# A change to a kernel

A Trainium2 kernel in raw Bass. Each change is traced through the code before it is run; then its result is given, and at the end why.

## The inputs

From the reference program:

~~~python
kernel_name = 'mk_gnn_preln_d4_gnn_r64_3d1b52'
~~~

The reference program's inputs, by name, type and shape:

~~~text
x: float32 [100000, 64]
src: int32 [50000]
dst: int32 [50000]
edge_attr_64: float32 [50000, 64]
L0_gnn_W3: float32 [128, 64]
L0_gnn_b3: float32 [128]
L0_gnn_W4: float32 [64, 128]
L0_gnn_b4: float32 [64]
L1_gnn_W: float32 [64, 64]
L1_gnn_b: float32 [64]
L1_gnn_eps: float32 []
L2_gnn_attn_w: float32 [1, 128]
L2_gnn_temp: float32 [9]
~~~

## The kernel

This version passes the check below. Parts that the changes do not touch are left out, as marked.

~~~python
_N, _E, _D = 100000, 50000, 64
def _build(nc, x, src, dst, edge_attr, W3, b3, W4, b4, W1, b1, eps, attn_w, temp, out):
    import math
    from contextlib import ExitStack
    import concourse.bass as bass
    from concourse import mybir
    f32, f16, i32 = mybir.dt.float32, mybir.dt.float16, mybir.dt.int32
    ALU = mybir.AluOpType
    ACT = mybir.ActivationFunctionType
    AXX = mybir.AxisListType.X
    ds = bass.ds
    P = 128
    N, E, D = _N, _E, _D
    HID = W3.shape[0]
    CH = 14
    NCH = 28
    COLS = CH * NCH
# ... lines 18 to 22 left out
    XC = COLS + 2
# ... lines 24 to 32 left out
    BIG = 1 << 22
# ... lines 34 to 37 left out
    K3 = 10
    logs = [math.log(2.0 + i) for i in range(1, K3 + 2)]
    mix = [v / sum(logs) for v in logs]
    ctx = ExitStack()
    with ctx:
        def sb(name, shape, dt=f32):
            return ctx.enter_context(nc.sbuf_tensor(name, shape, dt))
        def sem(name):
            return ctx.enter_context(nc.semaphore(name))
# ... lines 47 to 63 left out
        X = sb("X", [P, XC, D])
        colS = sb("colS", [P, COLS])
        mx = sb("mx", [P, COLS])
        dst_gat = sb("dst_gat", [P, COLS], i32)
        eidx = sb("eidx", [P, COLS], i32)
        dst_out = sb("dst_out", [P, COLS], i32)
        idxA = sb("idxA", [P, COLS], i32)
        idxC = sb("idxC", [P, COLS], i32)
# ... lines 72 to 78 left out
        after = sb("after", [P, COLS])
# ... lines 80 to 94 left out
        p512 = sb("p512", [P, 1], i32)
        fr = sb("fr", [P, 8])
        fidx = sb("fidx", [P, 8], i32)
        F_DST, F_SEAT, F_TAB, F_SEAT_W, F_TAB_W, F_OUT, F_TSEAT, F_TTAB = range(8)
        WI = sb("WI", [1, 16], i32)
        WB = sb("WB", [P, 16])
        wcol = sb("wcol", [P, 1])
        offs = sb("offs", [P, 1])
        shortI = sb("shortI", [1, 1], i32)
        allcT = sb("allcT", [P, P])
        c0T = sb("c0T", [P, P])
        noendT = sb("noendT", [1, P])
        ident = sb("ident", [P, P])
        w3 = sb("w3", [P, 2, D])
        w4 = sb("w4", [D, HID])
        w1 = sb("w1", [D, 2, D])
        w3T = sb("w3T", [P, HID])
        w4T = sb("w4T", [HID, D])
        w1T = sb("w1T", [P, D])
        w1Te = sb("w1Te", [P, D])
        b3c = sb("b3c", [HID, 1])
        b4b = sb("b4b", [P, D])
        b1b = sb("b1b", [P, D])
        eps1 = sb("eps1", [P, 1])
        attn = sb("attn", [P, 2 * D])
        tempb = sb("tempb", [P, K2 + 1])
        mixb = sb("mixb", [P, K3 + 1])
        wk = sb("wk", [P, 1])
        lneps = sb("lneps", [P, 1])
        zrow = sb("zrow", [1, AW])
        G = sb("G", [P, 2, CH, AW])
        idxs = sb("idxs", [P, 2, CH], i32)
        look = sb("look", [P, 2, CH])
        vals = sb("vals", [P, 2, CH])
        pair = sb("pair", [P, 2, CH, 2])
        xin = sb("xin", [P, 2, CH, D])
        own = xin
        SL = 2 * CH * D
        shared = sb("shared", [P, 2 * SL + 4 * P])
        assert CH * P == SL
        U = shared[0:HID, 0:SL].rearrange("p (h q n) -> p h q n", h=2, q=CH // 2)
        ea = shared[:, SL:2 * SL].rearrange("p (s j f) -> p s j f", s=2, j=CH)
        DT = shared[:, 2 * SL:2 * SL + 2 * P].rearrange("p (a b) -> p a b", a=2)
        ET = shared[:, 2 * SL + 2 * P:2 * SL + 4 * P].rearrange("p (a b) -> p a b", a=2)
        carry = sb("carry", [P, AW])
        agg = sb("agg", [P, CH, D])
        xm = sb("xm", [P, CH, D])
        st = sb("st", [P, CH, 6])
        lnw = sb("lnw", [P, 6, CH])
        rowsA = sb("rowsA", [P, CH, D])
        rowsB = sb("rowsB", [P, CH, D])
        rowsC = sb("rowsC", [P, CH, D])
        rowsD = sb("rowsD", [P, CH, AW])
        rowsE = sb("rowsE", [P, CH, D])
        hT = sb("hT", [P, CH // 2, P])
        chn = sb("chn", [P, 4, CH])
        sm = sb("sm", [P, 8, CH])
        ms = sb("ms", [P, CH + 1])
        dif = sb("dif", [P, 2 * CH])
# ... lines 154 to 159 stand in the diff
        MF = sb("MF", [P, P + 1])
        mrep = sb("mrep", [P, AW])
        row = sb("row", [1, 2, P + 1])
        fm = sb("fm", [P, 8])
        flat = X[:, :, :].rearrange("p a b -> p (a b)")
        assert 64 * COLS <= FC * D
        def early(k, n=1):
            return flat[:, k * COLS:(k + n) * COLS]
        dst0, next0, prev0, src0 = (early(k).bitcast(i32) for k in range(4))
        cont0, goes0, place0, after0, hm, tm, HT, clsadd, at0 = (early(k) for k in range(4, 13))
        placeI, end0, hi0, lo0 = (early(k).bitcast(i32) for k in range(13, 17))
        found = early(17, 2).rearrange("p (a b) -> p a b", b=2)
        live1, qs, live, depth, flags, got, pos = (early(k) for k in range(19, 26))
        pays, steps_of = [early(26), early(27)], [early(28).bitcast(i32), early(29).bitcast(i32)]
        bit = early(30).bitcast(i32)
        list1, dist1, listI = early(31), early(32).bitcast(i32), early(33).bitcast(i32)
        key, code, keys = early(34).bitcast(i32), early(35), [early(36), early(37)]
        sorted_key = early(38)
        clsP, dstP = early(39), early(40)
        hot = flat[:, 41 * COLS:41 * COLS + 4544].bitcast(f16)
        iota16 = hot[:, 0:LOB]
        NHOT = 7
        hot_lo = hot[:, LOB:(1 + NHOT) * LOB].rearrange("p (a b) -> p a b", a=NHOT)
        hot_hi = hot[:, (1 + NHOT) * LOB:(1 + NHOT) * LOB + NHOT * P].rearrange("p (a b) -> p a b", a=NHOT)
        iotaN = flat[:, 53 * COLS:53 * COLS + LOB].bitcast(i32)
        smap = flat[:, 56 * COLS:56 * COLS + LOB]
        lookN = flat[:, FC * D - 2 * LOB:FC * D].rearrange("p (a b) -> p a b", b=2)
        row_ac = [rowsA, rowsC]
        row_be = [rowsB, rowsE]
        row_d = [rowsD, G[:, 0, :, :]]
        xout = ea
        TR = ctx.enter_context(nc.psum_tensor("TR", [P, 1024], f32))
        HP = ctx.enter_context(nc.psum_tensor("HP", [P, 4, 512], f32))
        TR1 = ctx.enter_context(nc.psum_tensor("TR1", [P, 1024], f32))
        MI = HP[:, 3, :]
        HI = HP[:, 0:2, :]
        iotas = sem("iotas")
        cleared = sem("cleared")
        loaded = sem("loaded")
        weightsT = sem("weightsT")
        wcopied = sem("wcopied")
        dve_step = sem("dve_step")
        pool_step = sem("pool_step")
        map_cleared = sem("map_cleared")
        map_init = sem("map_init")
        ends_ready = sem("ends_ready")
        seated = [sem("seated0"), sem("seated1")]
        map_loaded = sem("map_loaded")
# ... lines 208 to 214 left out
        flags_stored = sem("flags_stored")
        counts_stored = sem("counts_stored")
        counts_loaded = sem("counts_loaded")
        short_ready = sem("short_ready")
        looked = [sem("looked0"), sem("looked1")]
        look_done = sem("look_done")
        widths_ready = sem("widths_ready")
        widths_stored = sem("widths_stored")
        widths_loaded = sem("widths_loaded")
        widest_ready = sem("widest_ready")
        widest_stored = sem("widest_stored")
        widest_loaded = sem("widest_loaded")
        order_ready = sem("order_ready")
        x_gathered = sem("x_gathered")
        gathered = [sem("gathered0"), sem("gathered1")]
        gathered3 = [sem("gathered3_0"), sem("gathered3_1")]
        used = [sem("used0"), sem("used1")]
        raw_ready = sem("raw_ready")
        raw_stored = [sem("raw_stored0"), sem("raw_stored1")]
        own_loaded = [sem("own_loaded0"), sem("own_loaded1")]
        attr_gathered = [sem("attr_gathered0"), sem("attr_gathered1")]
        attr_stored = [sem("attr_stored0"), sem("attr_stored1")]
        ea_loaded = [sem("ea_loaded0"), sem("ea_loaded1")]
        x_loaded = [sem("x_loaded0"), sem("x_loaded1")]
        x_free = [sem("x_free0"), sem("x_free1")]
        out_stored = [sem("out_stored0"), sem("out_stored1")]
        rows_ready = sem("rows_ready")
        stored = {k: sem(f"stored_{k}") for k in "abcde"}
        dense_stored = {k: [sem(f"dense_{k}0"), sem(f"dense_{k}1")] for k in "abcde"}
        var_ready = sem("var_ready")
        sd_ready = sem("sd_ready")
        dif_ready = sem("dif_ready")
        exp_ready = sem("exp_ready")
        mixed_ready = sem("mixed_ready")
        rowsT_ready = sem("rowsT_ready")
        rowsT_copied = sem("rowsT_copied")
        hid_ready = sem("hid_ready")
        hid_copied = sem("hid_copied")
        conv_ready = sem("conv_ready")
        conv_copied = sem("conv_copied")
        to_turn = sem("to_turn")
        turned = sem("turned")
        f_gathered = sem("f_gathered")
        f_rows = sem("f_rows")
        f_ready = sem("f_ready")
        f_stored = sem("f_stored")
        step_done = sem("step_done")
        final_ready = sem("final_ready")
# ... lines 263 to 268 stand in the diff
                eng.reg_mov(self.reg, start)
            def more(self, n):
                self.eng.reg_add(self.reg, self.reg, n)
                return self.reg
            def skip(self, n):
                self.eng.reg_add(self.reg, self.reg, n)
        FIRST = 1
        sp_waited, pool_waited, pe_waited = sem("sp_waited"), sem("pool_waited"), sem("pe_waited")
        def cols(t, c, n=CH):
            return t[:, ds(c * n, n)]
        def seats(table, first, c):
            return table[first:first + EP, :].rearrange("(p j) f -> p j f", p=P)[:, ds(c * CH, CH), :]
        def nodes(table, first):
            return table[ds(first, TILE), :].rearrange("(p j) f -> p j f", p=P)
        def wide(t, n=D):
            return t.unsqueeze(2).to_broadcast([t.shape[0], t.shape[1], n])
        def flat_rows(t, R):
# ... lines 286 to 291 stand in the diff
        block = ctx.enter_context(nc.Block())
        @block.sync
        def _(sp):
            r_used = [Reached(sp, f"sp_used{s}", FIRST) for s in (0, 1)]
            r_xf = [Reached(sp, f"sp_xf{s}", FIRST) for s in (0, 1)]
            sp.dma_start(w3[:, 0, :], W3).then_inc(loaded, 16)
            sp.dma_start(w3[:, 1, :], W3).then_inc(loaded, 16)
            sp.dma_start(w4[:, :], W4).then_inc(loaded, 16)
            sp.dma_start(w1[:, 0, :], W1).then_inc(loaded, 16)
            sp.dma_start(w1[:, 1, :], W1).then_inc(loaded, 16)
            sp.dma_start(b3c[:, :], b3.unsqueeze(1)).then_inc(loaded, 16)
            for t, v in ((b4b, b4), (b1b, b1), (tempb, temp)):
                sp.dma_start(t[:, :], v.unsqueeze(0).to_broadcast([P, t.shape[1]])).then_inc(loaded, 16)
            sp.dma_start(eps1[:, :], eps.unsqueeze(0).to_broadcast([P, 1])).then_inc(loaded, 16)
            sp.dma_start(attn[:, :], attn_w.to_broadcast([P, 2 * D])).then_inc(loaded, 16)
            sp.wait_ge(cleared, 1)
            B = P - 1
            for t, v, sh in ((dst0, dst, 0), (next0, dst, 1), (src0, src, 0)):
                sp.dma_start(t[0:B, :], v[sh:sh + B * COLS].rearrange("(p j) -> p j", j=COLS))\
                    .then_inc(loaded, 16)
                sp.dma_start(t[B:P, 0:LASTP - sh], v[B * COLS + sh:E].unsqueeze(0)).then_inc(loaded, 16)
            sp.dma_start(prev0[0:1, 1:COLS], dst[0:COLS - 1].unsqueeze(0)).then_inc(loaded, 16)
            sp.dma_start(prev0[1:B, :], dst[COLS - 1:B * COLS - 1].rearrange("(p j) -> p j", j=COLS))\
                .then_inc(loaded, 16)
            sp.dma_start(prev0[B:P, 0:LASTP + 1], dst[B * COLS - 1:E].unsqueeze(0)).then_inc(loaded, 16)
            sp.wait_ge(map_cleared, 1)
            sp.dma_start(seatmap.rearrange("(p j) f -> p (j f)", p=NHI), smap[0:NHI, :]).then_inc(map_init, 16)
            sp.wait_ge(zeros_ready, 1)
            for t, z in ((tab_d, N + ZERO), (alt_d, ZERO), (tab_e, N + ZERO), (alt_e, ZERO)):
                sp.dma_start(t[z:z + 1, :], zrow[:, 0:t.shape[1]]).then_inc(zeros_stored, 16)
            def load_tiles(first, last):
                with sp.Fori(first, last) as i:
                    for s in (0, 1):
                        sp.wait_ge(x_free[s], r_xf[s].reg)
                        sp.sem_inc(sp_waited, 1)
                        r_xf[s].skip(1)
                        sp.dma_start(xin[:, s, :, :], nodes(x, (2 * i + s) * TILE)).then_inc(x_loaded[s], 16)
            load_tiles(0, LEAD + 1)
            for s in (0, 1):
                sp.wait_ge(seated[s], 16 * COLS // 2)
            sp.dma_start(smap[0:NHI, :], seatmap.rearrange("(p j) f -> p (j f)", p=NHI)).then_inc(map_loaded, 16)
            sp.wait_ge(look_ready, 1)
            sp.dma_start(lookup.rearrange("(p j) f -> p j f", p=NHI), lookN[0:NHI, :, :])\
                .then_inc(look_stored, 16)
            load_tiles(LEAD + 1, NT // 2 - 1)
            for s in (0, 1):
                sp.wait_ge(x_free[s], r_xf[s].reg)
                sp.sem_inc(sp_waited, 1)
# ... lines 340 to 354 left out
            sp.dma_start(WB[:, 2:7], widest.rearrange("a o -> o a").to_broadcast([P, 5])).then_inc(widest_loaded, 16)
            r_fs = Reached(sp, "sp_fs")
            r_st = {k: Reached(sp, f"sp_stored_{k}", FIRST) for k in "abc"}
            for k, t in (("a", tab_a), ("b", tab_b), ("c", tab_c)):
# ... lines 359 to 365 left out
                with sp.Fori(0, NCH // 2) as i:
# ... lines 367 to 375 left out
        def _(pool):
            r_step = Reached(pool, "pool_steps")
# ... lines 378 to 389 left out
            def last_row(table):
                pool.reg_add(bound, zero, table.shape[0] - 1)
# ... lines 392 to 394 left out
            def scatter(table, index, frm, s):
                pool.indirect_dma_start(table, bass.IndirectOffsetOnAxis(ap=index, axis=0), frm, None,
                                        bounds_check=bound, oob_is_err=False).then_inc(s, 16)
            pool.iota(placeI[:, :], pattern=[[1, COLS]], base=0, channel_multiplier=COLS).then_inc(pool_step, 1)
            pool.wait_ge(pool_step, r_step.more(1))
            pool.sem_inc(pool_waited, 1)
            pool.iota(p512[:, :], pattern=[[1, 1]], base=0, channel_multiplier=512).then_inc(pool_step, 1)
            pool.wait_ge(pool_step, r_step.more(1))
            pool.sem_inc(pool_waited, 1)
            pool.iota(iotaN, pattern=[[1, LOB]], base=0, channel_multiplier=LOB).then_inc(pool_step, 1)
            pool.wait_ge(pool_step, r_step.more(1))
            pool.sem_inc(pool_waited, 1)
            pool.iota(iota16[:, :], pattern=[[1, LOB]], base=0, channel_multiplier=0,
                      allow_small_or_imprecise_dtypes=True).then_inc(pool_step, 1)
            pool.wait_ge(pool_step, r_step.more(1))
            pool.sem_inc(pool_waited, 1)
            pool.memset(ident[:, :], 0.0).then_inc(pool_step, 1)
            pool.wait_ge(pool_step, r_step.more(1))
            pool.sem_inc(pool_waited, 1)
            pool.affine_select(out=ident[:, :], in_=ident[:, :], compare_op=ALU.not_equal, fill=1.0,
                               base=0, pattern=[[-1, P]], channel_multiplier=1).then_inc(pool_step, 1)
            pool.wait_ge(pool_step, r_step.more(1))
# ... lines 417 to 420 left out
            last_row(seatmap)
            with pool.Fori(0, NCH // 2) as i:
                for s in (0, 1):
                    pool.tensor_copy(idxs[:, s, :], cols(end0, 2 * i + s))
                    pool.tensor_copy(vals[:, s, :], cols(place0, 2 * i + s)).then_inc(pool_step, 1)
                    pool.wait_ge(pool_step, r_step.more(1))
                    pool.sem_inc(pool_waited, 1)
                    last_row(seatmap)
                    for j in range(CH):
                        scatter(seatmap, idxs[:, s, j:j + 1], vals[:, s, j:j + 1], seated[s])
# ... lines 431 to 434 left out
            last_row(lookup)
            with pool.Fori(0, NCH // 2) as i:
                for s in (0, 1):
                    pool.tensor_copy(idxs[:, s, :], cols(src0, 2 * i + s)).then_inc(pool_step, 1)
                    pool.wait_ge(pool_step, r_step.more(1))
                    pool.sem_inc(pool_waited, 1)
                    last_row(lookup)
                    for j in range(CH):
                        gather(pair[:, s, j, :], lookup, idxs[:, s, j:j + 1], found_some[s])
                for s in (0, 1):
                    pool.wait_ge(found_some[s], r_fs2[s].more(16 * CH))
                    pool.sem_inc(pool_waited, 1)
                    pool.tensor_copy(found[:, ds((2 * i + s) * CH, CH), :], pair[:, s, :, :]).then_inc(pool_step, 1)
                    pool.wait_ge(pool_step, r_step.more(1))
# ... lines 449 to 454 left out
            with pool.Fori(0, LEVELS + 1):
# ... lines 456 to 466 left out
                last_row(flagtab)
                short_cols = pool.value_load(shortI[0:1, 0:1], min_val=0, max_val=COLS)
                with pool.Fori(0, NCH // 2) as i:
                    with pool.If(i * (2 * CH) < short_cols):
                        for s in (0, 1):
                            pool.tensor_copy(idxs[:, s, :], cols(listI, 2 * i + s)).then_inc(pool_step, 1)
                            pool.wait_ge(pool_step, r_step.more(1))
                            pool.sem_inc(pool_waited, 1)
                            last_row(flagtab)
                            for j in range(CH):
                                gather(look[:, s, j:j + 1], flagtab, idxs[:, s, j:j + 1], looked[s])
                        for s in (0, 1):
                            pool.wait_ge(looked[s], r_lk[s].more(16 * CH))
                            pool.sem_inc(pool_waited, 1)
                            pool.tensor_copy(cols(got, 2 * i + s), look[:, s, :]).then_inc(pool_step, 1)
                            pool.wait_ge(pool_step, r_step.more(1))
# ... lines 483 to 485 left out
            last_row(x)
            for j in range(COLS):
                gather(X[:, j, :], x, dst_gat[:, j:j + 1], x_gathered)
                if j % (2 * CH) == 2 * CH - 1:
                    pool.wait_ge(x_gathered, 16 * (j + 1))
            gather(X[:, FC, :], x, fidx[:, F_DST:F_DST + 1], x_gathered)
# ... lines 492 to 494 left out
            def attr_rows(c, first):
                pool.tensor_copy(idxs[:, 0, :], cols(eidx, c)).then_inc(pool_step, 1)
                pool.wait_ge(pool_step, r_step.more(1))
                pool.sem_inc(pool_waited, 1)
                last_row(edge_attr)
                for h in (0, 1):
# ... lines 501 to 503 left out
                    for j in range(h * half, h * half + half):
                        gather(G[:, 1, j, 0:D], edge_attr, idxs[:, 0, j:j + 1], attr_gathered[h])
                for h in (0, 1):
                    pool.wait_ge(attr_gathered[h], r_ag[h].more(16 * half))
                    pool.sem_inc(pool_waited, 1)
                    pool.dma_start(attr.rearrange("(p j) f -> p j f", p=P)[:, ds(c * CH + h * half, half), :],
                                   G[:, 1, h * half:h * half + half, 0:D]).then_inc(attr_stored[h], 16)
            attr_rows(0, True)
            with pool.Fori(1, NCH) as c:
# ... lines 513 to 515 left out
            def sweep(table, idx, W):
                with pool.Fori(0, NCH // 2) as i:
                    for s in (0, 1):
# ... lines 519 to 524 left out
                        pool.tensor_copy(idxs[:, s, :], cols(idx, 2 * i + s)).then_inc(pool_step, 1)
                        pool.wait_ge(pool_step, r_step.more(1))
                        pool.sem_inc(pool_waited, 1)
                        last_row(table)
                        for j in range(CH):
                            gather(G[:, s, j, 0:W], table, idxs[:, s, j:j + 1], gathered[s])
            def narrow_sweep(table, k, W, done):
                wide_to = pool.value_load(WI[0:1, ds(k, 1)], min_val=0, max_val=COLS)
                with pool.Fori(0, NCH // 2) as i:
                    with pool.If(i * (2 * CH) < wide_to):
                        for s in (0, 1):
# ... lines 536 to 541 left out
                            pool.tensor_copy(idxs[:, s, :], cols(idxC, 2 * i + s)).then_inc(pool_step, 1)
                            pool.wait_ge(pool_step, r_step.more(1))
                            pool.sem_inc(pool_waited, 1)
                            last_row(table)
                            for j in range(CH):
                                gather(G[:, s, j, 0:W], table, idxs[:, s, j:j + 1], done[s])
            def front_sums(table, at, last, W):
# ... lines 549 to 551 left out
                last_row(table)
                gather(tcar[:, 0:W], table, fidx[:, last:last + 1], f_gathered)
                gather(FR[:, 0, 0:W], table, fidx[:, at:at + 1], f_gathered)
            def front_rows(table, col, frm):
                pool.wait_ge(f_ready, r_fr.more(1))
                pool.sem_inc(pool_waited, 1)
                last_row(table)
                scatter(table, fidx[:, col:col + 1], frm, f_stored)
                pool.wait_ge(f_stored, r_fs.more(16))
                pool.sem_inc(pool_waited, 1)
            r_stored = {k: Reached(pool, f"pool_stored_{k}", FIRST) for k in "abcde"}
            front_rows(tab_a, F_TAB_W, fown[:, 0, :])
            pool.wait_ge(stored["a"], r_stored["a"].more(16 * NCH))
            pool.sem_inc(pool_waited, 1)
            pool.wait_ge(dense_stored["a"][0], FIRST + 16 * NT // 2)
            pool.wait_ge(dense_stored["a"][1], FIRST + 16 * NT // 2)
            pool.sem_inc(pool_waited, 1)
            pool.wait_ge(dense_stored["d"][0], FIRST + 16 * NT // 2)
            pool.wait_ge(dense_stored["d"][1], FIRST + 16 * NT // 2)
            pool.sem_inc(pool_waited, 1)
            sweep(tab_a, idxA, D)
            front_sums(raw, F_SEAT, F_TSEAT, D)
            front_rows(tab_b, F_TAB_W, rowsB[:, 0, :])
            pool.wait_ge(stored["b"], r_stored["b"].more(16 * NCH))
            pool.sem_inc(pool_waited, 1)
            pool.wait_ge(dense_stored["b"][0], FIRST + 16 * NT // 2)
            pool.wait_ge(dense_stored["b"][1], FIRST + 16 * NT // 2)
            pool.sem_inc(pool_waited, 1)
            sweep(tab_b, idxA, D)
            front_sums(raw, F_SEAT, F_TSEAT, D)
            front_rows(tab_c, F_TAB_W, rowsC[:, 0, :])
            pool.wait_ge(stored["c"], r_stored["c"].more(16 * NCH))
            pool.sem_inc(pool_waited, 1)
            pool.wait_ge(dense_stored["c"][0], FIRST + 16 * NT // 2)
            pool.wait_ge(dense_stored["c"][1], FIRST + 16 * NT // 2)
            pool.sem_inc(pool_waited, 1)
            sweep(tab_c, idxA, D)
            front_sums(raw, F_SEAT, F_TSEAT, D)
            front_rows(tab_d, F_TAB_W, rowsD[:, 0, :])
            pool.wait_ge(stored["d"], r_stored["d"].more(16 * NCH))
            pool.sem_inc(pool_waited, 1)
            pool.wait_ge(zeros_stored, 64)
            pool.wait_ge(step_done, r_sd.more(1))
            pool.sem_inc(pool_waited, 1)
            with pool.Fori(0, K2 // 2) as n:
                for table, to, k, at, last, put in ((tab_d, alt_d, 2 * n + 1, F_SEAT, F_TSEAT, F_SEAT_W),
                                                    (alt_d, tab_d, 2 * n + 2, F_TAB, F_TTAB, F_TAB_W)):
                    narrow_sweep(table, k, AW, gathered)
                    front_sums(to, at, last, AW)
                    front_rows(to, put, FR[:, 0, :])
                    pool.wait_ge(step_done, r_sd.more(1))
                    pool.sem_inc(pool_waited, 1)
            front_rows(tab_e, F_TAB_W, rowsE[:, 0, :])
            pool.wait_ge(stored["e"], r_stored["e"].more(16 * NCH))
            pool.sem_inc(pool_waited, 1)
# ... lines 607 to 626 stand in the diff
            r_rows = Reached(act, "act_rows")
            r_raw = Reached(act, "act_raw")
            r_rt = Reached(act, "act_rt")
            r_hid = Reached(act, "act_hid")
            r_dif = Reached(act, "act_dif")
            def root(R):
                act.wait_ge(var_ready, r_var.more(1))
                nc.scalar.activation(lnw[:, 4, 0:R], lnw[:, 3, 0:R], ACT.Sqrt, bias=lneps[:, 0:1],
                                     scale=1.0 / D).then_inc(sd_ready, 1)
            def turn_copy(R, T=TR):
                q = R // 2
                for a, b in ((0, min(q, 4)), (4, q)):
                    if b > a:
                        act.wait_ge(rowsT_ready, r_rt.more(1))
                        last = nc.scalar.activation(hT[:, a:b, :].rearrange("p a b -> p (a b)"),
                                                    T[:, a * P:b * P], ACT.Copy)
                last.then_inc(rowsT_copied, 1)
            def hidden_relu(R):
                q = R // 2
                for g, (a, b) in enumerate(((0, min(q, 4)), (4, q))):
                    if b > a:
                        act.wait_ge(hid_ready, r_hid.more(1))
                        for h in (0, 1):
                            last = nc.scalar.activation(U[:, h, a:b, :].rearrange("p a b -> p (a b)"),
                                                        HP[:, 2 * h + g, 0:(b - a) * P], ACT.Relu,
                                                        bias=b3c[:, 0:1])
                last.then_inc(hid_copied, 1)
            def hidden(R):
                turn_copy(R)
                hidden_relu(R)
            def store_rows(to, frm, s):
                act.wait_ge(rows_ready, r_rows.more(1))
                act.dma_start(to, frm).then_inc(s, 16)
            def store_raw(to, s, W):
                act.wait_ge(raw_ready, r_raw.more(1))
                act.dma_start(to, G[:, s, :, 0:W]).then_inc(raw_stored[s], 16)
            def exps():
                act.wait_ge(dif_ready, r_dif.more(1))
                nc.scalar.activation(expd[:, :], dif[:, :], ACT.Exp).then_inc(exp_ready, 1)
            for s in (0, 1):
                act.sem_inc(raw_stored[s], FIRST)
                act.sem_inc(out_stored[s], FIRST)
                for k in "abcde":
                    act.sem_inc(dense_stored[k][s], FIRST)
            for k in "abcde":
                act.sem_inc(stored[k], FIRST)
            r_be = [Reached(act, f"act_be{s}", FIRST) for s in (0, 1)]
# ... lines 674 to 716 left out
            with act.Fori(1, NT // 2 - 1) as i:
# ... lines 718 to 739 left out
            with act.Fori(0, NCH) as c:
                root(CH)
                store_rows(seats(tab_a, N, c), rowsA[:, :, :], stored["a"])
# ... lines 743 to 750 left out
            with act.Fori(0, NCH // 2 - 1) as i:
# ... lines 752 to 756 left out
            with act.Fori(0, NCH // 2) as i:
# ... lines 758 to 769 left out
            with act.Fori(0, NCH // 2 - 1) as i:
# ... lines 771 to 779 left out
            def step_d(table, first, k):
                wide_to = act.value_load(WI[0:1, ds(k, 1)], min_val=0, max_val=COLS)
                with act.Fori(0, NCH // 2) as i:
                    with act.If(i * (2 * CH) < wide_to):
# ... lines 784 to 790 left out
            with act.Fori(0, K2 // 2) as n:
                step_d(alt_d, 0, 2 * n + 1)
                step_d(tab_d, N, 2 * n + 2)
            with act.Fori(0, NCH) as c:
# ... lines 795 to 797 left out
            def step_e(table, first, k):
                wide_to = act.value_load(WI[0:1, ds(k, 1)], min_val=0, max_val=COLS)
                with act.Fori(0, NCH // 2) as i:
                    with act.If(i * (2 * CH) < wide_to):
                        for s in (0, 1):
                            store_raw(seats(table, first, 2 * i + s), s, D)
            with act.Fori(0, K3 // 2) as n:
# ... lines 805 to 807 left out
        def _(pe):
# ... lines 809 to 873 left out
            with pe.Fori(0, NCH - 2):
# ... lines 875 to 892 left out
            with pe.Fori(0, NT // 2 - 1):
# ... lines 894 to 902 left out
            with pe.Fori(0, NCH // 2):
# ... lines 904 to 912 left out
            with pe.Fori(0, NCH // 2):
                for s in (0, 1):
                    pe.wait_ge(mixed_ready, r_mix.more(1))
                    pe.sem_inc(pe_waited, 1)
                    linear([rowsA, rowsB][s], CH, TR_OF[s])
# ... lines 918 to 925 left out
            with pe.Fori(0, K2):
# ... lines 927 to 931 left out
            with pe.Fori(0, K3):
                carry_turns(D)
        @block.vector
        def _(dve):
# ... lines 936 to 952 left out
            def nth():
                steps[0] += 1
                return steps[0]
# ... lines 956 to 977 left out
            v.memset(X[:, FC + 1:XC, :], 0.0)
            v.memset(dinv[:, :], 0.0)
            v.memset(dnorm[:, :], 0.0)
            v.memset(WB[:, :], float(COLS))
# ... lines 982 to 984 left out
            v.memset(offs[:, :], float(ZERO))
# ... lines 986 to 994 left out
            v.tensor_scalar(place0, placeI, float(N), None, ALU.add)
            v.tensor_scalar(eps1[:, :], eps1[:, :], 1.0, None, ALU.add).then_inc(dve_step, 1)
            dve.wait_ge(dve_step, nth())
            v.scalar_tensor_tensor(end0, goes0, float(BIG), dst0, ALU.mult, ALU.add).then_inc(dve_step, 1)
# ... lines 999 to 1010 left out
            v.tensor_scalar(at0, dst0, float(PAD), None, ALU.is_lt).then_inc(dve_step, 1)
# ... lines 1012 to 1069 left out
            with dve.Fori(1, NCH) as c:
# ... lines 1071 to 1101 left out
            def xcols(c):
                return X[:, ds(c * CH, CH), :]
# ... lines 1104 to 1114 left out
            def stage_a(xr, dv, R, ready):
                norm(xr, rowsA[:, 0:R, :], R)
                v.tensor_tensor(rowsA[:, 0:R, :], rowsA[:, 0:R, :], wide(dv), ALU.mult).then_inc(dve_step, 1)
# ... lines 1118 to 1191 left out
            def dense_pairs(n):
                with dve.Fori(0, n):
# ... lines 1194 to 1207 left out
            v.tensor_scalar(at0, dst0, float(N), None, ALU.is_lt)
            v.scalar_tensor_tensor(qs, found[:, :, 0], float(-N), tmpB[:, :], ALU.add, ALU.mult)
            v.tensor_scalar(live1, found[:, :, 0], float(N), None, ALU.is_ge).then_inc(dve_step, 1)
            dve.wait_ge(dve_step, nth())
            v.tensor_tensor(live1, live1, at0, ALU.mult)
            v.tensor_scalar(after0, placeI, place0[:, 0:1], float(N), ALU.subtract, ALU.add).then_inc(dve_step, 1)
# ... lines 1214 to 1294 left out
            for c in range(7, -1, -1):
                v.tensor_scalar(qs, depth, float(c), None, ALU.is_equal).then_inc(dve_step, 1)
# ... lines 1297 to 1314 left out
            v.tensor_scalar(key, after0, -1.0, float(COLS - 1 + 512), ALU.mult, ALU.add).then_inc(dve_step, 1)
# ... lines 1316 to 1320 left out
            def in_order(pay, to):
                a, b = keys
                v.tensor_tensor(a.bitcast(i32), key, pay, ALU.bitwise_or).then_inc(dve_step, 1)
# ... lines 1324 to 1332 left out
                v.tensor_single_scalar(to, sorted_key.bitcast(i32), (1 << 18) - 1, op=ALU.bitwise_and).then_inc(dve_step, 1)
                dve.wait_ge(dve_step, nth())
            v.tensor_scalar(bit, dst0, float(N), None, ALU.min).then_inc(dve_step, 1)
# ... lines 1336 to 1338 left out
            v.tensor_single_scalar(hi0, sorted_key.bitcast(i32), 18, op=ALU.logical_shift_right)
            v.tensor_single_scalar(lo0, sorted_key.bitcast(i32), 27, op=ALU.logical_shift_right).then_inc(dve_step, 1)
# ... lines 1341 to 1343 left out
            v.tensor_scalar(dst_gat[:, :], dstP, float(N - 1), None, ALU.min)
# ... lines 1345 to 1347 left out
            v.tensor_scalar(pays[0], hi0, -1.0, float(COLS - 1), ALU.mult, ALU.add).then_inc(dve_step, 1)
            dve.wait_ge(dve_step, nth())
            v.tensor_scalar(eidx[:, :], pays[0], place[:, 0:1], float(E - 1), ALU.add, ALU.min)
# ... lines 1351 to 1394 left out
            v.scalar_tensor_tensor(fr[:, 5:6], fr[:, 3:4], float(BIG), fr[:, 4:5], ALU.mult, ALU.add).then_inc(dve_step, 1)
# ... lines 1396 to 1400 left out
            v.tensor_scalar(fidx[:, F_TAB:F_TAB + 1], fr[:, 4:5], float(N), None, ALU.add)
            v.tensor_scalar(fidx[:, F_TTAB:F_TTAB + 1], fr[:, 7:8], float(N), None, ALU.add)
            v.tensor_scalar(fidx[:, F_TAB_W:F_TAB_W + 1], fr[:, 5:6], float(N), None, ALU.add)
            v.scalar_tensor_tensor(fidx[:, F_OUT:F_OUT + 1], fr[:, 3:4], float(BIG), fr[:, 2:3],
                                   ALU.mult, ALU.add)
            v.tensor_scalar(tmpA[:, :], ends[:, :], float(-BIG), float(BIG), ALU.mult, ALU.add).then_inc(dve_step, 1)
            dve.wait_ge(dve_step, nth())
            v.scalar_tensor_tensor(tmpA[:, :], front[:, :], float(BIG), tmpA[:, :], ALU.mult, ALU.add).then_inc(dve_step, 1)
            dve.wait_ge(dve_step, nth())
            v.tensor_tensor(dst_out[:, :], dstP, tmpA[:, :], ALU.add)
# ... lines 1411 to 1414 left out
            v.tensor_scalar(code, found[:, :, 0], float(N), None, ALU.is_lt)
            v.tensor_scalar(pays[1], pays[1], float(1 << 17), None, ALU.add).then_inc(dve_step, 1)
# ... lines 1417 to 1431 left out
            v.scalar_tensor_tensor(szf[:, :], lo0, float(COLS), qs, ALU.mult, ALU.add)
            v.tensor_scalar(pays[0], live, float(-BIG), float(BIG), ALU.mult, ALU.add)
# ... lines 1434 to 1438 left out
            v.scalar_tensor_tensor(pays[1], pays[1], float(N), live, ALU.add, ALU.mult)
            v.tensor_scalar(szf[:, :], szf[:, :], float(-ZERO), None, ALU.add).then_inc(dve_step, 1)
# ... lines 1441 to 1485 left out
            v.tensor_copy(WB[:, 7:16], WB[:, 6:7].to_broadcast([P, 9])).then_inc(dve_step, 1)
            dve.wait_ge(dve_step, nth())
            v.tensor_copy(WI[:, :], WB[0:1, :]).then_inc(dve_step, 1)
            dve.wait_ge(dve_step, nth())
            dve.wait_ge(x_gathered, 16 * (COLS + 1))
            with dve.Fori(0, NCH) as c:
                fresh()
                v.tensor_copy(chn[:, 0, :], dinv[:, ds(c * CH, CH)]).then_inc(dve_step, 1)
# ... lines 1494 to 1498 left out
            stage_a(X[:, FC:XC, :], dinv[:, FC:XC], 2, f_rows)
            v.tensor_copy(fown[:, :, :], rowsA[:, 0:2, :]).then_inc(dve_step, 1)
# ... lines 1501 to 1552 left out
            def sums_a(c, s):
                v.tensor_copy(chn[:, 2 * s, :], cols(cont, c))
                v.tensor_copy(chn[:, 2 * s + 1, :], dinv[:, ds(c * CH, CH)]).then_inc(dve_step, 1)
# ... lines 1556 to 1575 left out
            with dve.Fori(0, NCH // 2 - 1) as i:
# ... lines 1577 to 1606 left out
            with dve.Fori(0, NCH // 2) as i:
                fresh()
                for s in (0, 1):
                    c = 2 * i + s
                    v.tensor_copy(chn[:, 0, :], cols(cont, c))
                    v.tensor_copy(chn[:, 1, :], dinv[:, ds(c * CH, CH)]).then_inc(dve_step, 1)
# ... lines 1613 to 1619 left out
            stage_c(FR[:, :, 0:D], fown[:, :, :], dinv[:, FC:XC], X[:, FC:XC, :], 2, f_ready)
# ... lines 1621 to 1623 left out
            mixed_c = [rowsA, rowsB]
# ... lines 1625 to 1647 left out
            with dve.Fori(0, NCH // 2 - 1) as i:
# ... lines 1649 to 1661 left out
            stage_d(X[:, FC:XC, :], 2, f_ready)
            v.tensor_copy(fm[:, 2:3], rowsD[:, 0, D + 1:D + 2]).then_inc(dve_step, 1)
            dve.wait_ge(dve_step, nth())
            def spread():
                v.copy_predicated(s2V[:, :], front[:, :].bitcast(i32),
# ... lines 1667 to 1686 left out
            def next_seats():
# ... lines 1688 to 1691 left out
                v.tensor_scalar(offs[:, :], offs[:, :], -1.0, float(N + 2 * ZERO), ALU.mult, ALU.add).then_inc(dve_step, 1)
# ... lines 1693 to 1699 left out
            def step_d(k):
                v.tensor_copy(wcol[:, :], WB[:, ds(k, 1)])
                v.tensor_copy(wk[:, :], tempb[:, ds(k, 1)]).then_inc(dve_step, 1)
# ... lines 1703 to 1706 left out
                wide_to = dve.value_load(WI[0:1, ds(k, 1)], min_val=0, max_val=COLS)
                with dve.Fori(0, NCH // 2) as i:
                    with dve.If(i * (2 * CH) < wide_to):
# ... lines 1710 to 1783 left out
                v.tensor_tensor(IT[0:AW, :], TF[0:AW, 0:P], c0T[0:AW, :], ALU.mult).then_inc(dve_step, 1)
                dve.wait_ge(dve_step, nth())
                to_pe()
                v.tensor_scalar(DT[0:AW, 0, :], c0T[0:AW, :], -NEG, NEG, ALU.mult, ALU.add).then_inc(dve_step, 1)
                dve.wait_ge(dve_step, nth())
                v.tensor_tensor(TF[0:AW, 0:P], MF[0:AW, 0:P], c0T[0:AW, :], ALU.mult).then_inc(dve_step, 1)
                dve.wait_ge(dve_step, nth())
                v.tensor_tensor(TF[0:AW, 0:P], TF[0:AW, 0:P], DT[0:AW, 0, :], ALU.add).then_inc(dve_step, 1)
                dve.wait_ge(dve_step, nth())
                to_pe()
                v.tensor_copy(fm[:, 1:2], MI[:, 256:257]).then_inc(dve_step, 1)
                dve.wait_ge(dve_step, nth())
                at_front(fm[:, 0:1], mx[:, :])
                v.tensor_tensor(fm[:, 3:4], fm[:, 0:1], fm[:, 1:2], ALU.max).then_inc(dve_step, 1)
                dve.wait_ge(dve_step, nth())
                v.tensor_scalar(fm[:, 4:6], fm[:, 0:2], fm[:, 3:4], None, ALU.subtract).then_inc(dve_step, 1)
                dve.wait_ge(dve_step, nth())
                dve.sem_inc(dif_ready, 1)
                dve.wait_ge(exp_ready, r_exp.more(1))
                v.tensor_scalar(FR[:, 0, :], FR[:, 0, :], fm[:, 6:7], None, ALU.mult).then_inc(dve_step, 1)
                dve.wait_ge(dve_step, nth())
                v.scalar_tensor_tensor(FR[:, 0, :], MI[:, 128:128 + AW], fm[:, 7:8], FR[:, 0, :],
                                       ALU.mult, ALU.add).then_inc(dve_step, 1)
                dve.wait_ge(dve_step, nth())
                dve.sem_inc(f_ready, 1)
                v.reciprocal(fm[:, 4:5], FR[:, 0, D + 2:D + 3]).then_inc(dve_step, 1)
                dve.wait_ge(dve_step, nth())
                v.tensor_tensor(fm[:, 2:3], fm[:, 4:5], FR[:, 0, D + 1:D + 2], ALU.mult).then_inc(dve_step, 1)
                dve.wait_ge(dve_step, nth())
                v.tensor_tensor(fm[:, 4:5], fm[:, 4:5], wk[:, :], ALU.mult).then_inc(dve_step, 1)
                dve.wait_ge(dve_step, nth())
                v.scalar_tensor_tensor(X[:, FC, :], FR[:, 0, 0:D], fm[:, 4:5], X[:, FC, :],
                                       ALU.mult, ALU.add).then_inc(dve_step, 1)
                dve.wait_ge(dve_step, nth())
                next_seats()
                spread()
                dve.wait_ge(f_stored, r_fs.more(16))
            with dve.Fori(1, K2 + 1) as k:
                fresh()
                step_d(k)
            with dve.Fori(0, NCH) as c:
                fresh()
                dve.wait_ge(stored["e"], r_stored["e"].reg)
                r_stored["e"].skip(16)
                stage_e(xcols(c), CH, rows_ready)
            dve.wait_ge(stored["e"], r_stored["e"].reg)
            v.tensor_copy(idxC[:, :], idxA[:, :]).then_inc(dve_step, 1)
            dve.wait_ge(dve_step, nth())
# ... lines 1832 to 1841 stand in the diff
                    with dve.If(i * (2 * CH) < wide_to):
                        fresh()
                        for s in (0, 1):
                            c = 2 * i + s
                            g = G[:, s, :, 0:D]
                            v.tensor_copy(chn[:, 0, :], cols(cont, c))
                            v.tensor_copy(chn[:, 2, :], dnorm[:, ds(c * CH, CH)])
                            v.tensor_copy(chn[:, 1, :], cols(snE, c)).then_inc(dve_step, 1)
                            dve.wait_ge(dve_step, nth())
                            dve.wait_ge(gathered3[s], r_gat3[s].more(16 * CH))
                            v.tensor_tensor(g, g, wide(chn[:, 1, :]), ALU.mult).then_inc(dve_step, 1)
                            dve.wait_ge(dve_step, nth())
                            sums(s, D, chn[:, 0, :])
                            v.tensor_tensor(g, g, wide(chn[:, 2, :]), ALU.mult).then_inc(dve_step, 1)
                            dve.wait_ge(dve_step, nth())
                            dve.sem_inc(raw_ready, 1)
                            v.scalar_tensor_tensor(xcols(c), g, wk[:, 0:1], xcols(c), ALU.mult, ALU.add).then_inc(dve_step, 1)
                            dve.wait_ge(dve_step, nth())
                            dve.sem_inc(used[s], 1)
                fresh()
                carry_in(D)
                v.tensor_scalar(FR[:, 0, 0:D], FR[:, 0, 0:D], dnorm[:, FC:FC + 1], None, ALU.mult).then_inc(dve_step, 1)
                dve.wait_ge(dve_step, nth())
                dve.sem_inc(f_ready, 1)
                next_seats()
# ... lines 1867 to 1872 stand in the diff
                step_e(k)
            dve.sem_inc(final_ready, 1)
_ARGS = ["x", "src", "dst", "edge_attr_64", "L0_gnn_W3", "L0_gnn_b3", "L0_gnn_W4", "L0_gnn_b4",
         "L1_gnn_W", "L1_gnn_b", "L1_gnn_eps", "L2_gnn_attn_w", "L2_gnn_temp"]
def kernel(**inputs):
    import numpy as np
    import concourse.bacc as bacc
    from concourse import mybir
    from concourse.bass_utils import run_bass_kernel_spmd
    nc = bacc.Bacc("TRN2", target_bir_lowering=False, num_devices=1)
    arrays, args = {}, []
    for name in _ARGS:
        a = np.ascontiguousarray(inputs[name])
        if a.ndim == 0:
            a = a.reshape(1)
        arrays[f"in_{name}"] = a
        args.append(nc.dram_tensor(f"in_{name}", a.shape, mybir.dt.from_np(a.dtype), kind="ExternalInput").ap())
    out = nc.dram_tensor("out", [_N, _D], mybir.dt.float32, kind="ExternalOutput").ap()
    _build(nc, *args, out)
    r = run_bass_kernel_spmd(nc, [arrays], core_ids=[0])
    return r.results[0]["out"]
~~~

## The check

Each version is built for the chip and then run in the instruction-level simulator with its race detector on. The run must end, and the outputs must be finite and agree with the reference within bounds. A version can fail by a data race, a semaphore race, a deadlock, NaN or inf, wrong values, a read of memory that it has not written, or a refusal by the build. The simulator fills memory that was never written with NaN and refuses most reads of bytes that still belong to an earlier tile. The race detector takes semaphore waits and drains, with what follows from them, as order. Queue order serves between TensorE's matmuls and transposes, except in the row-tile case below; on another engine it does not order a compute instruction's write after an earlier compute instruction's read, whatever the distance. It also counts as data races, when nothing orders them, two engines on one PSUM bank and 32-partition quadrant, reads included; two matmuls from different row tiles of one tiling mode into one bank and quadrant; and two Pool instructions in which different Q7 cores both read or both write the same 16 partitions, the cores being counted from each operand's start partition. A wait on an engine's compute instruction covers its earlier compute instructions. Most reads of SBUF or PSUM bytes last written under another tensor's name are refused, padding included.

## Change 1, to the kernel above

~~~diff
--- before.py
+++ after.py
@@ -154,6 +154,10 @@
         expd = sb("expd", [P, 2 * CH])
         FR = sb("FR", [P, 2, AW])
         tcar = sb("tcar", [P, AW])
+        oidx = sb("oidx", [P, CH], i32)
+        ok = sb("ok", [P, 1])
+        again = sb("again", [P, 16])
+        againI = sb("againI", [1, 16], i32)
         fown = sb("fown", [P, 2, D])
         TF = sb("TF", [P, P + 1])
         IT = sb("IT", [P, P])
@@ -263,6 +267,8 @@
         final_stored = sem("final_stored")
         zeros_ready = sem("zeros_ready")
         zeros_stored = sem("zeros_stored")
+        early_ready = sem("early_ready")
+        early_stored = sem("early_stored")
         class Reached:
             def __init__(self, eng, name, start=0):
                 self.eng, self.reg = eng, eng.alloc_register(name)
@@ -286,6 +292,7 @@
             return t.unsqueeze(1).to_broadcast([P, R, t.shape[1]])
         TILES = [t * TILE for t in range(NT - 1)] + [N - TILE]
         TR_OF = [TR, TR1]
+        EARLY = COLS - CH * K3
         LEAD, LEVELS = 1, 4
         DURING = [7, 3, 2, 1, 1]
         PAIRS = NT // 2 - 1
@@ -607,20 +614,44 @@
             pool.wait_ge(dense_stored["e"][0], FIRST + 16 * NT // 2)
             pool.wait_ge(dense_stored["e"][1], FIRST + 16 * NT // 2)
             pool.sem_inc(pool_waited, 1)
+            r_er = Reached(pool, "pool_er")
+            r_es = Reached(pool, "pool_es", 16 * CH * K3)
+            def early_rows(a, b):
+                if a == 0:
+                    pool.wait_ge(early_ready, r_er.more(1))
+                    pool.sem_inc(pool_waited, 1)
+                last_row(out)
+                for j in range(a, b):
+                    scatter(out, oidx[:, j:j + 1], rowsA[:, j, :], early_stored)
             with pool.Fori(0, K3 // 2) as n:
                 for table, to, k, at, last, put in ((tab_e, alt_e, 2 * n + 1, F_SEAT, F_TSEAT, F_SEAT_W),
                                                     (alt_e, tab_e, 2 * n + 2, F_TAB, F_TTAB, F_TAB_W)):
                     narrow_sweep(table, k, D, gathered3)
+                    early_rows(0, CH - 4)
                     front_sums(to, at, last, D)
+                    early_rows(CH - 4, CH)
                     front_rows(to, put, FR[:, 0, 0:D])
                     pool.wait_ge(step_done, r_sd.more(1))
                     pool.sem_inc(pool_waited, 1)
             pool.wait_ge(final_ready, 1)
             last_row(out)
-            for j in range(COLS):
+            static = [j for j in range(COLS) if not EARLY <= j < COLS - CH]
+            for j in static:
                 scatter(out, dst_out[:, j:j + 1], X[:, j, :], final_stored)
             scatter(out, fidx[:, F_OUT:F_OUT + 1], X[:, FC, :], final_stored)
-            pool.wait_ge(final_stored, 16 * (COLS + 1))
+            with pool.Fori(2, K3 + 1) as k:
+                again = pool.value_load(againI[0:1, ds(k, 1)], min_val=0, max_val=1)
+                with pool.If(again > 0):
+                    pool.tensor_copy(rowsA[:, :, :], X[:, ds(COLS - k * CH, CH), :])
+                    pool.tensor_copy(idxs[:, 0, :], dst_out[:, ds(COLS - k * CH, CH)]).then_inc(pool_step, 1)
+                    pool.wait_ge(pool_step, r_step.more(1))
+                    pool.sem_inc(pool_waited, 1)
+                    last_row(out)
+                    for j in range(CH):
+                        scatter(out, idxs[:, 0, j:j + 1], rowsA[:, j, :], early_stored)
+                    pool.wait_ge(early_stored, r_es.more(16 * CH))
+                    pool.sem_inc(pool_waited, 1)
+            pool.wait_ge(final_stored, 16 * (len(static) + 1))
         @block.scalar
         def _(act):
             r_var = Reached(act, "act_var")
@@ -1832,10 +1863,25 @@
             stage_e(X[:, FC:XC, :], 2, f_ready)
             dve.wait_ge(f_stored, r_fs.more(16))
             begin()
+            r_es = Reached(dve, "dve_es")
+            for k in range(K3 + 1):
+                v.memset(again[:, k:k + 1], float(COLS - k * CH))
+            v.memset(again[:, K3 + 1:16], float(COLS)).then_inc(dve_step, 1)
+            dve.wait_ge(dve_step, nth())
+            v.tensor_tensor(again[:, :], WB[:, :], again[:, :], ALU.is_gt).then_inc(dve_step, 1)
+            dve.wait_ge(dve_step, nth())
+            v.tensor_copy(againI[:, :], again[0:1, :])
+            v.tensor_scalar(again[:, :], again[:, :], float(BIG), None, ALU.mult).then_inc(dve_step, 1)
+            dve.wait_ge(dve_step, nth())
             def step_e(k):
                 v.tensor_copy(wcol[:, :], WB[:, ds(k, 1)])
+                v.tensor_copy(ok[:, :], again[:, ds(k, 1)])
                 v.tensor_copy(wk[:, :], mixb[:, ds(k, 1)]).then_inc(dve_step, 1)
                 dve.wait_ge(dve_step, nth())
+                v.tensor_scalar(oidx[:, :], dst_out[:, ds(COLS - k * CH, CH)], ok[:, 0:1], None, ALU.add)
+                v.tensor_copy(rowsA[:, :, :], X[:, ds(COLS - k * CH, CH), :]).then_inc(dve_step, 1)
+                dve.wait_ge(dve_step, nth())
+                dve.sem_inc(early_ready, 1)
                 begin()
                 wide_to = dve.value_load(WI[0:1, ds(k, 1)], min_val=0, max_val=COLS)
                 with dve.Fori(0, NCH // 2) as i:
@@ -1867,6 +1913,7 @@
                 v.scalar_tensor_tensor(X[:, FC, :], FR[:, 0, 0:D], wk[:, 0:1], X[:, FC, :],
                                        ALU.mult, ALU.add).then_inc(dve_step, 1)
                 dve.wait_ge(dve_step, nth())
+                dve.wait_ge(early_stored, r_es.more(16 * CH))
                 dve.wait_ge(f_stored, r_fs.more(16))
             with dve.Fori(1, K3 + 1) as k:
                 fresh()
~~~

### Trace

1. The hunks, in the diff's order.
   - SBUF tensors: `oidx` [128,14] i32, `ok` [128,1], `again` [128,16], `againI` [1,16] i32.
   - Semaphores `early_ready` and `early_stored`; constant `EARLY = COLS - CH * K3`.
   - Pool: registers `r_er` and `r_es`, and `early_rows`, which scatters `rowsA` into `out` through `oidx` in two parts per step.
   - Pool tail: `static` columns, a loop over k = 2..10 that repeats a chunk when `againI[k]` is set, and a changed final wait.
   - DVE before `step_e`: building of `again` and `againI`.
   - DVE inside `step_e`: `ok`, `oidx`, `rowsA`, an increment of `early_ready`, and at the end a wait on `early_stored`.

2. Space and names. Growth is about 56 + 4 + 64 + 64 bytes per partition before padding. The total cannot be formed because allocation lines are left out. In the Pool function the Python name `again` becomes a local register value. That function uses only `againI` as a tensor, and the DVE function still sees the tensor `again`. No clash follows.

3. Column cover. COLS = 14 * 28 = 392 and EARLY = 392 - 140 = 252. `static` holds 0..251 and 378..391, which is 266 columns. Chunk k starts at 392 - 14k: k = 1 at 378, k = 2 at 364, k = 5 at 322, k = 10 at 252. So k = 2..10 cover 252..377 exactly. For k = 1, `WB` keeps the memset 392 and the printed loads write only columns 2..6 and 7..15, so 392 > 378 sets the flag and the early scatter goes out of bounds. The closing wait is 16 * 267, matching 266 static scatters plus the front one. The cover is complete.

4. Are early values final? A chunk is stored early in step k when `WB[k] <= 392 - 14k`. The loop processes pairs with `i * 28 < wide_to`, so with a width of 350 pair 12 (336..363) runs beyond the width. Columns past the width should then add nothing, which rests on the construction of widths and `idxC` in lines left out. `again` is made from the same `WB` as `WI`. The printed lines show no wrong value here.

5. Index range. `oidx` is `dst_out` plus 0 or 2^22. `dst_out` carries at most a few multiples of 2^22, under 2^24, where fp32 arithmetic on VectorE is still exact, as the Trainium skill's VectorE page puts the limit. The scatter skips such indices by `bounds_check`. A skipped scatter still has to increment, as existing scatters with BIG already require.

6. The counts on `early_stored`. Each step issues 10 + 4 = 14 scatters, 224 in all. DVE's `r_es.more(16 * CH)` waits 224 in step 1, 1120 in step 5 and 2240 in step 10. The next step's first scatter waits for `early_ready`, which DVE raises only after that wait, so no later increment can fill an earlier wait. Pool's `r_es` starts at 16 * 14 * 10 = 2240 and asks 2464 on the first repeated chunk. Repeats are gated by `final_ready`. These counts hold.

7. Can the two engines block each other? DVE raises `early_ready` before its sweep; Pool consumes it after `narrow_sweep`. Pool issues the last four scatters after `front_sums` and before `front_rows` waits on `f_ready`, which does not depend on those scatters. DVE waits on `early_stored` after raising `f_ready`. No cycle appears.

8. `rowsA`, `oidx` and `idxs` reuse. DVE writes `rowsA` and `oidx` with `.then_inc(dve_step, 1)`, waits, then raises `early_ready`; both writes are visible to the DMAs. The next overwrite follows the full 224 count. In the tail, Pool overwrites `rowsA` after `final_ready`, which follows DVE's last `early_stored` wait, and each repeat ends with its own full wait. These close.

9. Rows of `out`. Static, early and repeated scatters belong to different seats, with non-ending seats out of bounds. The earlier dense stores into `out` count on `out_stored`; whether these are ordered before step 1 lies in left-out lines, so it stays open and carries no verdict.

10. The DVE setup. Eleven memsets write columns 0..10, the last writes 11..15 and increments; the wait covers the earlier ones. `tensor_tensor(again, WB, again, ALU.is_gt)` increments and is waited. Next come:
    `v.tensor_copy(againI[:, :], again[0:1, :])`
    `v.tensor_scalar(again[:, :], again[:, :], float(BIG), None, ALU.mult).then_inc(dve_step, 1)`
    `dve.wait_ge(dve_step, nth())`
    The first reads 64 bytes of `again` on partition 0. The second overwrites all of `again`, those 64 bytes included. Does a wait lie between them? The copy carries no `then_inc`, and the only wait comes after the overwriting instruction. Only VectorE queue order separates read and write, and the check does not count that as ordering a write after an earlier read. The wait after the second covers the copy too late.

11. Could the helper `v` add a wait? Its definition is left out, but the printed code spells out `.then_inc(dve_step, 1)` and `dve.wait_ge(dve_step, nth())` by hand around dependent instructions. An automatic wait in `v` would make these pointless. The in-place multiply's own read and write are one instruction and raise nothing further. The overlap in step 10 is therefore unordered on every schedule, since this straight-line code always executes once.

12. `ok` is copied from `again` after the multiply's wait, and its later overwrite follows the waits of `step_e`. `againI` is read by Pool after `final_ready`. These close.

13. Weighing. The early-store protocol, counts and coverage stand up. The certain fault is the write of `again` over the unordered read for `againI`, met before the first `step_e`. Values would probably be right in program order, so the forecast is a data race reported by the detector.

Verdict before the run: it fails with a data race (chance of passing: 10 in 100).

### Result

The version failed with a data race.

~~~text
RaceCondition: Single-core race (core 0)
WRITE(again) without proper synchronization with prior op READ(again) which is DVE instruction #14824, but this WRITE is only synchronized with DVE instructions through #14823.
Prior Instruction I-10839 : DVE TensorCopy wait:S[dve_step]>=18 out=[dt.int32@againI_set:[[16, 1], [1, 16]]] in=[dt.float32@again_set:[[16, 1], [1, 16]]] 
Current Instruction I-10840 : DVE TensorScalarPtr out=[dt.float32@again_set:[[16, 128], [1, 16]]] in=[dt.float32@again_set:[[16, 128], [1, 16]], 4194304] op0=AluOpType.mult reverse0=False op1=AluOpType.bypass reverse1=False apply_transpose=False is_tensor_scalar_addr=False is_scalar_tensor_tensor=False is_tensor_tensor_scan=False negate_second_output=False  update:S[dve_step]++1
~~~

## Trying a fix

Step 10 found this fault. I-10839, DVE instruction #14824, reads `again` for `againI`; I-10840 multiplies `again` in place and is synchronized only through #14823. The copy needs its own `dve_step` increment and a wait before the multiply.

~~~diff
--- before.py
+++ after.py
@@ -1871,5 +1871,6 @@
             v.tensor_tensor(again[:, :], WB[:, :], again[:, :], ALU.is_gt).then_inc(dve_step, 1)
             dve.wait_ge(dve_step, nth())
-            v.tensor_copy(againI[:, :], again[0:1, :])
+            v.tensor_copy(againI[:, :], again[0:1, :]).then_inc(dve_step, 1)
+            dve.wait_ge(dve_step, nth())
             v.tensor_scalar(again[:, :], again[:, :], float(BIG), None, ALU.mult).then_inc(dve_step, 1)
             dve.wait_ge(dve_step, nth())
~~~

The new wait stands between the read of `again` for `againI` and the multiply that overwrites it. One increment matches one `nth()`, and the next `begin()` or `fresh()` likely takes up the longer count as it does elsewhere. No space is added. The remaining risk is a hidden fault: the order of the dense stores into `out` before the early scatters, or earlier readers of `rowsA`, both in left-out lines. A pass is more likely than not. Chance of passing: 78 in 100.

The patched version passed the check.

The run confirms that the order between the read of `again` for `againI` and the multiply was the only fault the check reported; the patched version was not run on a chip. The patch cures it with one real wait, keeps every part of the change and gives up only the overlap of those two instructions. How `begin()` and `fresh()` take up the count was a guess at left-out lines; the pass bears it out here.

## Why change 1 failed

The rule that decides the case is the check's: on VectorE, queue order does not order a compute instruction's write after an earlier compute instruction's read, whatever the distance. Nothing protected these lines before the change, since it brought in `again`, its reader and its rewrite together.

For a chip the matter is unclear. The Trainium skill's PSUM page calls the engine's queue strict FIFO. The VectorE page says the next op normally starts after the pipe drains, yet warns that the drain is no data-visibility fence; its measured stale cases are reads after writes. Neither settles a write after a read. A chip run of this pair: not run.

The trace in hindsight. The forecast was right, and step 10 decided it. Step 11's doubt, whether `v` adds a wait, is settled: the message shows the write unsynchronized with that read.

Step 3 goes further than the printed lines in "so 392 > 378 sets the flag": the flag for k = 1 compares `WB` column 1, and `WB[:, 2:7]` and `WB[:, 7:16]` leave that column alone only in the printed lines. Writers may stand in left-out lines, so the firm value is just the threshold, 392 - 14 = 378.

Step 9 is wrong that static, early and repeated scatters belong to different seats. The early and the repeated scatter of chunk k name the same columns, and the columns of chunk 1 are in `static` too. What keeps their writes apart is the flag, which adds 2^22 to `oidx` so that the early scatter is skipped; for k = 2..10 it also decides whether the chunk is repeated.

Steps 4 and 9 rested on left-out lines. The patched version leaves those lines as they were and passes, so the check found no fault there.

To carry over. When a VectorE compute instruction reads a buffer and a later one overwrites any of the bytes read, check that a wait which covers the read, or an explicit drain, stands between the read and the overwrite. The increment may be on the reader or on a later VectorE compute instruction before the overwrite, since a wait on an engine's compute instruction covers its earlier compute instructions. A wait after the overwrite comes too late for this check.
